# Head attention: turning the row maxima with a Vector-engine block transpose, and splitting the value product into column halves between the score matmuls

A Trainium2 kernel in raw Bass, reviewed for correctness before it was run.

## The reference

~~~python
import numpy as np
import jax
import jax.numpy as jnp
def _softmax(x, axis=-1):
    return jax.nn.softmax(x, axis=axis)
def _gelu(x):
    return jax.nn.gelu(x, approximate=True)
def _silu(x):
    return jax.nn.silu(x)
def _sigmoid(x):
    return jax.nn.sigmoid(x)
def _layernorm(x, axis=-1, eps=1e-05):
    m = jnp.mean(x, axis=axis, keepdims=True)
    v = jnp.var(x, axis=axis, keepdims=True)
    return (x - m) / jnp.sqrt(v + eps)
def _scatter_add(tgt, idx, src, axis=0):
    return tgt.at[idx].add(src)
def _segment_sum(src, seg, n):
    return jax.ops.segment_sum(src, seg, n)
kernel_name = 'mk_prb_d1_jaxref_r4_27c7b6'
def setup_inputs(seed: int=0):
    np.random.seed(seed)
    _w = jnp.asarray
    def _L0_attn_setup():
        import jax, jax.numpy as jnp
        import numpy as np
        B, S, D = (4, 512, 256)
        key = jax.random.key(seed)
        k1, k2 = jax.random.split(key)
        x = jax.random.normal(k1, (B, S, D), dtype=jnp.float32)
        W = jax.random.normal(k2, (2 * D, D), dtype=jnp.float32) * 0.02
        return {'x': x, 'W': W}
    _L0_attn_in = _L0_attn_setup()
    def _L0_ffn_setup():
        import jax, jax.numpy as jnp
        import numpy as np
        D = 256
        H = 16
        DH = D // H
        DC = D // 4
        HID = 512
        G = 2
        EPG = 4
        E = G * EPG
        TOPK = 2
        EPS = 1e-06
        B, T = (2, 512)
        def _rope_sincos(t, dh):
            inv_freq = 1.0 / 10000.0 ** (jnp.arange(0, dh, 2, dtype=jnp.float32) / dh)
            ang = jnp.arange(t, dtype=jnp.float32)[:, None] * inv_freq[None, :]
            return (jnp.sin(ang), jnp.cos(ang))
        def _apply_rope(x, sin, cos):
            x1 = x[..., ::2]
            x2 = x[..., 1::2]
            r = jnp.stack([x1 * cos - x2 * sin, x1 * sin + x2 * cos], axis=-1)
            return r.reshape(x.shape)
        def _swiglu(x):
            a, b = jnp.split(x, 2, axis=-1)
            return jax.nn.silu(a) * b
        def _rmsnorm(x, w):
            return x * jax.lax.rsqrt(jnp.mean(x * x, axis=-1, keepdims=True) + EPS) * w
        key = jax.random.key(seed)
        ks = jax.random.split(key, 14)
        s = 0.02
        return {'src': jax.random.normal(ks[0], (B, T, D), jnp.float32), 'Wq': jax.random.normal(ks[1], (D, D), jnp.float32) * s, 'Wk_c': jax.random.normal(ks[2], (D, DC), jnp.float32) * s, 'Wv_c': jax.random.normal(ks[3], (D, DC), jnp.float32) * s, 'Wk': jax.random.normal(ks[4], (DC, D), jnp.float32) * s, 'Wv': jax.random.normal(ks[5], (DC, D), jnp.float32) * s, 'Wo': jax.random.normal(ks[6], (D, D), jnp.float32) * s, 'W_shared_in': jax.random.normal(ks[7], (D, 2 * HID), jnp.float32) * s, 'W_shared_out': jax.random.normal(ks[8], (HID, D), jnp.float32) * s, 'W1_shared': jax.random.normal(ks[9], (D, 2 * HID), jnp.float32) * s, 'W2_experts': jax.random.normal(ks[10], (E, HID, D), jnp.float32) * s, 'Wg_gate': jax.random.normal(ks[11], (D, G), jnp.float32) * s, 'We_gate': jax.random.normal(ks[12], (D, E), jnp.float32) * s, 'group_bias': jnp.zeros((G,), jnp.float32), 'expert_bias': jnp.zeros((E,), jnp.float32), 'norm1_w': jnp.ones((D,), jnp.float32), 'norm2_w': jnp.ones((D,), jnp.float32)}
    _L0_ffn_in = _L0_ffn_setup()
    _d = {'L0_attn_x': _L0_attn_in['x'], 'L0_attn_W': _L0_attn_in['W'], 'L0_ffn_Wq': _L0_ffn_in['Wq'], 'L0_ffn_Wk_c': _L0_ffn_in['Wk_c'], 'L0_ffn_Wv_c': _L0_ffn_in['Wv_c'], 'L0_ffn_Wk': _L0_ffn_in['Wk'], 'L0_ffn_Wv': _L0_ffn_in['Wv'], 'L0_ffn_Wo': _L0_ffn_in['Wo'], 'L0_ffn_W_shared_in': _L0_ffn_in['W_shared_in'], 'L0_ffn_W_shared_out': _L0_ffn_in['W_shared_out'], 'L0_ffn_W1_shared': _L0_ffn_in['W1_shared'], 'L0_ffn_W2_experts': _L0_ffn_in['W2_experts'], 'L0_ffn_Wg_gate': _L0_ffn_in['Wg_gate'], 'L0_ffn_We_gate': _L0_ffn_in['We_gate'], 'L0_ffn_group_bias': _L0_ffn_in['group_bias'], 'L0_ffn_expert_bias': _L0_ffn_in['expert_bias'], 'L0_ffn_norm1_w': _L0_ffn_in['norm1_w'], 'L0_ffn_norm2_w': _L0_ffn_in['norm2_w']}
    _x0 = _d['L0_attn_x']
    _d['L0_attn_x'] = jax.random.normal(jax.random.fold_in(jax.random.key(seed), 1), (4, 1024, 256), dtype=_x0.dtype)
    del _x0
    return _d
def reference(L0_attn_x, L0_attn_W, L0_ffn_Wq, L0_ffn_Wk_c, L0_ffn_Wv_c, L0_ffn_Wk, L0_ffn_Wv, L0_ffn_Wo, L0_ffn_W_shared_in, L0_ffn_W_shared_out, L0_ffn_W1_shared, L0_ffn_W2_experts, L0_ffn_Wg_gate, L0_ffn_We_gate, L0_ffn_group_bias, L0_ffn_expert_bias, L0_ffn_norm1_w, L0_ffn_norm2_w):
    def _L0_attn_ref(x, W):
        import jax, jax.numpy as jnp
        import numpy as np
        B, S, D = (4, 512, 256)
        d = x.shape[-1]
        kv = x @ W.T
        K, V = (kv[..., :d], kv[..., d:])
        n = x.shape[-2]
        causal = jnp.tril(jnp.ones((n, n), dtype=bool))
        mask = jnp.where(causal, jnp.float32(0.0), -jnp.inf).astype(x.dtype)
        scores = jnp.einsum('bqd,bkd->bqk', x, K) + mask
        attn = jax.nn.softmax(scores, axis=-1)
        return x + jnp.einsum('bqk,bkd->bqd', attn, V)
    def _L0_ffn_ref(src, Wq, Wk_c, Wv_c, Wk, Wv, Wo, W_shared_in, W_shared_out, W1_shared, W2_experts, Wg_gate, We_gate, group_bias, expert_bias, norm1_w, norm2_w):
        import jax, jax.numpy as jnp
        import numpy as np
        D = 256
        H = 16
        DH = D // H
        DC = D // 4
        HID = 512
        G = 2
        EPG = 4
        E = G * EPG
        TOPK = 2
        EPS = 1e-06
        B, T = (2, 512)
        def _rope_sincos(t, dh):
            inv_freq = 1.0 / 10000.0 ** (jnp.arange(0, dh, 2, dtype=jnp.float32) / dh)
            ang = jnp.arange(t, dtype=jnp.float32)[:, None] * inv_freq[None, :]
            return (jnp.sin(ang), jnp.cos(ang))
        def _apply_rope(x, sin, cos):
            x1 = x[..., ::2]
            x2 = x[..., 1::2]
            r = jnp.stack([x1 * cos - x2 * sin, x1 * sin + x2 * cos], axis=-1)
            return r.reshape(x.shape)
        def _swiglu(x):
            a, b = jnp.split(x, 2, axis=-1)
            return jax.nn.silu(a) * b
        def _rmsnorm(x, w):
            return x * jax.lax.rsqrt(jnp.mean(x * x, axis=-1, keepdims=True) + EPS) * w
        Bb, Tt, C = src.shape
        q = (src @ Wq).reshape(Bb, Tt, H, DH).transpose(0, 2, 1, 3)
        k = (src @ Wk_c @ Wk).reshape(Bb, Tt, H, DH).transpose(0, 2, 1, 3)
        v = (src @ Wv_c @ Wv).reshape(Bb, Tt, H, DH).transpose(0, 2, 1, 3)
        sin, cos = _rope_sincos(Tt, DH)
        q = _apply_rope(q, sin, cos)
        k = _apply_rope(k, sin, cos)
        attn = jnp.einsum('bhqd,bhkd->bhqk', q, k) / np.sqrt(DH).astype(np.float32)
        attn = jax.nn.softmax(attn, axis=-1)
        sa = jnp.einsum('bhqk,bhkd->bhqd', attn, v)
        sa = sa.transpose(0, 2, 1, 3).reshape(Bb, Tt, C) @ Wo
        x = _rmsnorm(src + sa, norm1_w)
        S = Bb * Tt
        flat = x.reshape(S, C)
        shared = _swiglu(flat @ W_shared_in) @ W_shared_out
        g_probs = jax.nn.softmax(flat @ Wg_gate + group_bias, -1)
        g_idx = jnp.argmax(g_probs, axis=-1)
        e_logits = flat @ We_gate + expert_bias
        e_group = jnp.arange(E) // EPG
        in_group = e_group[None, :] == g_idx[:, None]
        e_probs = jax.nn.softmax(jnp.where(in_group, e_logits, -jnp.inf), -1)
        g_prob = jnp.take_along_axis(g_probs, g_idx[:, None], axis=1)
        p_expert = e_probs * g_prob
        topv, topi = jax.lax.top_k(p_expert, TOPK)
        w = jnp.zeros((S, E), flat.dtype).at[jnp.arange(S)[:, None], topi].set(topv)
        h = _swiglu(flat @ W1_shared)
        routed = jnp.zeros_like(shared)
        for e in range(E):
            routed = routed + h @ W2_experts[e] * w[:, e:e + 1]
        out = x + (shared + routed).reshape(Bb, Tt, C)
        return _rmsnorm(out, norm2_w)
    x = L0_attn_x
    xn = _layernorm(x, axis=-1)
    x = x + _L0_attn_ref(xn, L0_attn_W) + _L0_ffn_ref(xn, L0_ffn_Wq, L0_ffn_Wk_c, L0_ffn_Wv_c, L0_ffn_Wk, L0_ffn_Wv, L0_ffn_Wo, L0_ffn_W_shared_in, L0_ffn_W_shared_out, L0_ffn_W1_shared, L0_ffn_W2_experts, L0_ffn_Wg_gate, L0_ffn_We_gate, L0_ffn_group_bias, L0_ffn_expert_bias, L0_ffn_norm1_w, L0_ffn_norm2_w)
    return x
_drawn_inputs = setup_inputs
def setup_inputs(seed=0):
    import zlib
    import numpy as np
    out = dict(_drawn_inputs(seed))
    spreads = {'L0_ffn_group_bias': (0.0, 0.8),
     'L0_ffn_expert_bias': (0.0, 0.8),
     'L0_ffn_norm1_w': (1.0, 0.2),
     'L0_ffn_norm2_w': (1.0, 0.2)}
    factors = {'L0_ffn_Wq': 8.0,
     'L0_ffn_Wk_c': 8.0,
     'L0_ffn_Wv_c': 8.0,
     'L0_ffn_Wk': 8.0,
     'L0_ffn_Wv': 8.0,
     'L0_ffn_Wo': 8.0,
     'L0_ffn_W_shared_in': 6.492,
     'L0_ffn_W_shared_out': 6.516,
     'L0_ffn_W1_shared': 8.0,
     'L0_ffn_W2_experts': 8.0,
     'L0_ffn_Wg_gate': 8.0,
     'L0_ffn_We_gate': 8.0}
    for name, (base, spread) in spreads.items():
        noise = np.random.default_rng([zlib.crc32(name.encode()), seed]).standard_normal(out[name].shape)
        drawn = base * np.exp(spread * noise) if base else spread * noise
        out[name] = jnp.asarray(drawn.astype(out[name].dtype))
    for name, factor in factors.items():
        out[name] = (out[name] * factor).astype(out[name].dtype)
    return out
~~~

## The kernel before

This version passed the check below.

Parts that the change does not touch are left out, as marked.

~~~python
import concourse.bass as bass
from concourse import mybir
from contextlib import ExitStack, contextmanager
import itertools
import math
F32 = mybir.dt.float32
BF16 = mybir.dt.bfloat16
F32R = mybir.dt.float32r
ACT = mybir.ActivationFunctionType
ALU = mybir.AluOpType
AX = mybir.AxisListType
P = 128
B, S, D = 4, 1024, 256
N = B * S
CH = 512
NCH = N // CH
TPC = CH // P
KD = D // P
H, DH = 16, 16
GH = 4
NG = H // GH
VW = 2 * DH
HID, E = 512, 8
EPG = 4
KH = HID // P
GATES = 2 + E
ROW = D + E + 1
DC = D // 4
QT = S // P
LN_EPS, RMS_EPS = 1e-5, 1e-6
MASKED = -3.0e38
HI, LO = 0, 1
PASSES = ((HI, HI), (HI, LO), (LO, HI))
QTERM = (HI, HI, LO)
KTERM = (HI, LO, HI)
NT = len(QTERM)
DOTS = NT * DH
SHIFT = 2
ROWS = DOTS + SHIFT
SIDES = 2
SIDE_AT = P // SIDES
PAIRS = GH // SIDES
@contextmanager
def stage_semaphores(nc):
    taken = []
    def take(name):
        taken.append(nc.alloc_semaphore(name))
        return taken[-1]
    yield take
    nc.clear_and_free_semaphores(taken)
    nc.all_engine_barrier()
class Waits:
    def __init__(self, sp, passed):
        self.sp, self.passed = sp, passed
    def ge(self, sem, value):
        self.sp.wait_ge(sem, value)
        self.sp.sem_inc(self.passed, 1)
class HeadInputs:
    RING = 3
    AHEAD = RING - 1
    LOADS = 2 * NT * SIDES
    PLACE = PAIRS * S * 4
    def __init__(self, nc, ctx, q_d, k_d, vh_d):
# ... lines 64 to 66 left out
        self.base, self.all = base, ctx.enter_context(nc.sbuf_tensor("h_place", [P, 2 * self.AHEAD * PAIRS * S], F32))
# ... lines 68 to 73 left out
        self.values = ctx.enter_context(nc.sbuf_tensor("h_values", [P, QT, GH, DH], F32))
        for r in range(self.AHEAD):
            self.add_values(nc, ctx)
    def add_values(self, nc, ctx):
        self.vh.append(ctx.enter_context(nc.sbuf_tensor(f"h_v{len(self.vh)}", [P, QT, GH, VW], F32)))
    def add_set(self, nc, ctx):
        for name, sets in (("h_q", self.q6), ("h_k", self.k6)):
            sets.append(ctx.enter_context(nc.sbuf_tensor(f"{name}{len(sets)}", [P, PAIRS, S], F32R)))
# ... lines 82 to 90 left out
    def load(self, eng, n, signal):
        q_d, k_d, _ = self.dram
        t0, h0, r = (n // NG) * S, (n % NG) * GH, n % self.RING
        for t in range(NT):
            for dst, src, term in ((self.q6, q_d, QTERM[t]), (self.k6, k_d, KTERM[t])):
                theirs = src[term, h0 * DH:(h0 + GH) * DH, t0:t0 + S]\
                    .rearrange("(p g d) t -> g d p t", g=SIDES, d=DH)
                for g in range(SIDES):
                    row = g * SIDE_AT + t * DH
                    eng.dma_start(dst[r][row:row + DH, :, :].bitcast(F32), theirs[g]).then_inc(signal, 16)
    def load_values(self, eng, n, signal):
        t0, h0 = (n // NG) * S, (n % NG) * GH
# ... lines 103 to 107 left out
class Turning:
    LINKS = 5
    STORES = 4
    def __init__(self, nc, ctx, sem, heads, q_d, k_d):
        sb = lambda name, shape, dt=F32: ctx.enter_context(nc.sbuf_tensor(name, shape, dt))
# ... lines 113 to 123 left out
    def high(self, act, it, s):
        act.wait_ge(self.rot_done[s], it + 1)
        act.wait_ge(self.parts_stored[s], it * self.STORES * 16)
        self.nc.scalar.activation(self.parts[s][:, HI, :, :], self.rot[:, :, :], ACT.Copy).then_inc(self.hi_done[s], 1)
    def partners(self, s):
        for half in range(2):
# ... lines 130 to 155 left out
def project(nc, sem, x, w_kv_t, w_q, w_kc, w_vc, w_k, w_v, rope_cos, rope_sin,
            xn_d, xnT_d, kaT_d, va_d, vh_d, causal, turning):
    with ExitStack() as ctx:
        sb = lambda name, shape, dt=F32: ctx.enter_context(nc.sbuf_tensor(name, shape, dt))
# ... lines 160 to 182 left out
        ps = [ctx.enter_context(nc.psum_tensor(f"p_ps{i}", [P, 2, CH], F32)) for i in range(4)]
        T, KA, VA, Q, KVC, K, V = range(7)
        BANKS = {T: 0, KVC: 1, KA: 2, VA: 3, Q: 0, K: 1, V: 2}
# ... lines 186 to 200 left out
        LINKS = 3
        TURNS = NCH // 2
# ... lines 203 to 215 left out
        CAUSAL_FROM = NCH - 2
        passed = sem("p_passed")
        with nc.Block() as block:
            @block.gpsimd
            def _(pool):
                causal.constants(pool)
                pool.wait_ge(tables, 32)
                def sine(it, s):
                    for half in range(2):
                        pool.wait_ge(sw_done[s], it * 2 + half + 1)
                        for j in range(half * KD, (half + 1) * KD):
                            last = nc.gpsimd.tensor_tensor(swap[:, j, :], swap[:, j, :], sin[:, s, :], ALU.mult)
                        last.then_inc(sin_done[s], 1)
                def slot(it, s, c):
                    if exists(c, -1):
# ... lines 231 to 233 left out
            def _(sp):
                wait = Waits(sp, passed)
                rows = lambda a, t0: a[bass.ds(t0, CH), :].rearrange("(j p) d -> p j d", p=P)
                cols = lambda a, t0: a[:, bass.ds(t0, CH)].rearrange("(m p) t -> p m t", p=P)
# ... lines 238 to 240 left out
                def store_norm(it, s):
                    t0 = (it * 2 + s) * CH
                    wait.ge(xn_done[s], it + 1)
                    sp.dma_start(rows(xn_d, t0), xn[s][:, :, :]).then_inc(st["xn"][s], 16)
                def store_causal(it, s):
                    t0 = (it * 2 + s) * CH
                    wait.ge(taken[T][s], it + 1)
                    sp.dma_start(cols(xnT_d, t0), xnT[s][:, :, :]).then_inc(st["xnT"][s], 16)
                    wait.ge(taken[KA][s], it + 1)
                    sp.dma_start(cols(kaT_d, t0), kaT[s][:, :, :]).then_inc(st["kaT"][s], 16)
                    wait.ge(taken[VA][s], it + 1)
                    sp.dma_start(rows(va_d, t0), va[s][:, :, :]).then_inc(st["va"][s], 16)
                def store_values(it, s):
                    t0 = (it * 2 + s) * CH
                    wait.ge(taken[V][s], it + 1)
                    sp.dma_start(rows(vh_d, t0), vh[s][:, :, :]).then_inc(st["vh"][s], 16)
                def store_parts(it, s):
                    t0 = (it * 2 + s) * CH
                    wait.ge(lo_done[s], it + 1)
                    turning.store(sp, t0, s, st["parts"][s])
                def slot(it, s, c):
# ... lines 262 to 339 left out
            def _(dve):
# ... lines 341 to 356 left out
                def norm(it, s):
# ... lines 358 to 365 left out
                    ins.then_inc(xn_done[s], 1)
                def turn(it, s, before):
                    dve.wait_ge(taken[Q][s], it + 1)
                    dve.wait_ge(taken[K][s], it + 1)
# ... lines 370 to 373 left out
                    turning.partners(s)
                def turned(it, s):
                    for half in range(2):
                        at = slice(half * KD, (half + 1) * KD)
# ... lines 378 to 380 left out
                def low(it, s):
                    dve.wait_ge(hi_done[s], it + 1)
                    nc.vector.tensor_tensor(parts[s][:, LO, :, :], rot[:, :, :], parts[s][:, HI, :, :].bitcast(F32),
                                            ALU.subtract).then_inc(lo_done[s], 1)
                def slot(it, s, c):
                    if exists(c, 1):
# ... lines 387 to 456 left out
class CausalInputs:
    LOADS = 2
    CONSTS = 4
    def __init__(self, nc, ctx, sem, xnT_d, kaT_d, va_d, x):
        self.nc = nc
        self.turned, self.by_rows = (xnT_d, kaT_d), (va_d, x)
        self.ident = ctx.enter_context(nc.sbuf_tensor("c_ident", [P, P], F32))
        self.mask = ctx.enter_context(nc.sbuf_tensor("c_mask", [P, P], F32))
# ... lines 465 to 476 left out
    def add_set(self, nc, ctx):
        s = len(self.sets)
        sb = lambda name, shape: ctx.enter_context(nc.sbuf_tensor(f"{name}{s}", shape, F32))
# ... lines 480 to 489 left out
def causal_attention(nc, sem, inputs, ya_d, heads, turning):
    with ExitStack() as ctx:
        sb = lambda name, shape, dt=F32: ctx.enter_context(nc.sbuf_tensor(name, shape, dt))
# ... lines 493 to 504 left out
        sc = [ctx.enter_context(nc.psum_tensor(f"a_sc{i}", [P, S], F32)) for i in range(2)]
        tp = [ctx.enter_context(nc.psum_tensor(f"a_tp{i}", [P, 4, P], F32)) for i in range(2)]
        out = [ctx.enter_context(nc.psum_tensor(f"a_out{i}", [P, CH], F32)) for i in range(2)]
# ... lines 508 to 530 left out
        U = B * QT
        ORDER = [t for i in range(QT // 2) for t in (QT - 1 - i, i)]
        where = lambda u: (u // QT, ORDER[u % QT])
        PIECES = 2
        SPLIT_AT = 4
        GROUPS = [[(g, min(4, i + 1 - g)) for g in range(0, i + 1, 4)] for i in range(QT)]
        FIRST = [sum(len(GROUPS[where(v)[1]]) for v in range(u)) for u in range(U)]
        piece = lambda n: slice(n * QT // PIECES, (n + 1) * QT // PIECES)
        with nc.Block() as block:
# ... lines 540 to 629 left out
            def _(act):
# ... lines 631 to 643 left out
                for u in range(U):
# ... lines 645 to 648 left out
                    nc.scalar.activation(probs[u % 2][:, 0:(i + 1) * P], sc[u % 2][:, 0:(i + 1) * P], ACT.Exp,
                                         bias=negm[u % 2][:, :], accum_out=rowsum[u % 2][:, :])\
                        .then_inc(exp_done[u % 2], 1)
                    if u >= 2:
                        act.wait_ge(mixed[u % 2], u // 2)
                    for g, (first, count) in enumerate(GROUPS[i]):
                        f = FIRST[u] + g
                        act.wait_ge(turned[f % 2], f // 2 + 1)
                        nc.scalar.activation(pT[u % 2][HI][:, first:first + count, :], tp[f % 2][:, 0:count, :],
                                             ACT.Copy).then_inc(turned_rounded[f % 2], 1)
# ... lines 659 to 668 left out
            def _(dve):
                def maximum(u):
                    _, i = where(u)
                    dve.wait_ge(scored[u % 2], u // 2 + 1)
# ... lines 673 to 675 left out
                    nc.vector.tensor_reduce(negm[u % 2][:, :], sc[u % 2][:, 0:(i + 1) * P], AX.X, ALU.max,
                                            negate=True).then_inc(max_done[u % 2], 1)
                def finish(u):
                    b, i = where(u)
# ... lines 680 to 692 left out
                turning.partners(1)
                dve.wait_ge(inputs.const_set, CausalInputs.CONSTS)
                maximum(0)
                maximum(1)
                for u in range(U):
                    b, i = where(u)
                    dve.wait_ge(exp_done[u % 2], u // 2 + 1)
                    if u >= 2:
                        dve.wait_ge(ya_done[u % 2], u // 2)
# ... lines 702 to 719 left out
class FeedForwardWeights:
    def __init__(self, nc, ctx, w_o, ws_in, ws_out, w1, w2, w_g, w_e, b_g, b_e, n1_w, n2_w):
        sb = lambda name, shape, dt=F32: ctx.enter_context(nc.sbuf_tensor(name, shape, dt))
# ... lines 723 to 741 left out
class Chunk:
    def __init__(self, nc, ctx, ot_d, xn_d):
        sb = lambda name, shape: ctx.enter_context(nc.sbuf_tensor(name, shape, F32))
# ... lines 745 to 749 left out
    VALUES = 4 * KD * 16
    def load_values(self, eng, c, signal):
        for m in range(KD):
            for g in range(2):
# ... lines 754 to 756 left out
                eng.dma_start(self.val[at, m, :], src[:, 0:DH, :]).then_inc(signal, 16)
                eng.dma_start(self.tot[at, m, :], src[:, DH:VW, :]).then_inc(signal, 16)
    def load_xn(self, eng, c, signal):
        eng.dma_start(self.xn[:, :, :], self.dram[1][bass.ds(c * CH, CH), :].rearrange("(j p) d -> p j d", p=P))\
# ... lines 761 to 787 left out
class Routing:
    SA = KH
    CONSTS = 12
    SENDS = TPC * 16
    WT, TOKEN = D, D + E
    def __init__(self, nc, ctx, heads, ffw, chunk, xs_d):
        sem = ctx.enter_context(stage_semaphores(nc))
        sb = lambda name, shape, dt: ctx.enter_context(nc.sbuf_tensor(name, shape, dt))
# ... lines 796 to 806 left out
        R = GATES
# ... lines 808 to 840 left out
    def constants(self, pool):
        gp, done = self.nc.gpsimd, self.const_set
        ident, earlier = self.ident, self.earlier
        gp.memset(ident, 0.0).then_inc(done, 1)
        gp.memset(self.before[:, 0, :], 1.0).then_inc(done, 1)
        gp.memset(earlier, 1.0).then_inc(done, 1)
# ... lines 847 to 851 left out
        gp.affine_select(out=ident, in_=ident, compare_op=ALU.not_equal, fill=1.0,
                         base=0, pattern=[[-1, P]], channel_multiplier=1).then_inc(done, 1)
        b2 = self.before[:, 0, :].rearrange("p (e j) -> p e j", j=E)
        gp.affine_select(out=b2, in_=b2, compare_op=ALU.is_gt, fill=0.0,
                         base=0, pattern=[[1, E], [-1, E]], channel_multiplier=0).then_inc(done, 1)
        gp.affine_select(out=earlier, in_=earlier, compare_op=ALU.is_gt, fill=0.0,
                         base=0, pattern=[[1, P]], channel_multiplier=-1).then_inc(done, 1)
        iota = lambda out, step, base, by: gp.iota(out, pattern=[[step, TPC]], base=base, channel_multiplier=by,
                                                   allow_small_or_imprecise_dtypes=True)
# ... lines 861 to 871 left out
    def out_projection(self, pe, c, fills, tiles):
# ... lines 873 to 881 left out
        if tiles[-1] == TPC - 1:
            ins.then_inc(fills.made, 1)
    def turn(self, pe, key, fills, src):
        pe.wait_ge(*fills.emptied(key))
        ps = fills.buffer(key)
# ... lines 887 to 954 left out
    def route(self, dve, c, fills):
# ... lines 956 to 965 left out
        v.tensor_tensor(groups(exs), groups(lg), emax[:, :, :].unsqueeze(3).broadcast_to([P, TPC, 2, EPG]),
                        ALU.subtract).then_inc(self.logits, 1)
    def flag(self, dve, c):
        v, gp, flags = self.nc.vector, self.gp, self.flags
# ... lines 970 to 1030 left out
def head_attention(nc, inputs, ot_d, ffw, chunk, routing):
    with ExitStack() as ctx:
        sb = lambda name, shape, dt=F32: ctx.enter_context(nc.sbuf_tensor(name, shape, dt))
        sem = ctx.enter_context(stage_semaphores(nc))
        sems = lambda name, n: [sem(f"{name}{i}") for i in range(n)]
        RING = HeadInputs.RING
        AHEAD = HeadInputs.AHEAD
        LOADS = HeadInputs.LOADS
        STEPS = B * NG
        NQ = S // CH
        UNITS = NQ * QT
        FILLS = UNITS * GH
        ITEMS = PAIRS * QT * NQ
        PER = ITEMS // UNITS
        BANKS = 3
        LEAD = 4
        HELD = PER
        PR = 2
        TILES = GH * QT
        inputs.add_set(nc, ctx)
        q6, k6, vh = inputs.q6, inputs.k6, inputs.vh
        probs = [sb(f"h_p{i}", [P, GH, CH]) for i in range(PR)]
        outT = [sb(f"h_o{i}", [P, CH]) for i in range(NQ)]
        room = Room(chunk.saT[:, :, :].rearrange("p k t -> p (k t)"), 0, KD * CH)
        ident = room.take(P)
        halfmax = [room.take(ITEMS, SIDES) for i in range(2)]
        negm = room.take(TILES)
        mparts = sb("h_mparts", [TILES, SHIFT, P], F32R)
        sk = [ctx.enter_context(nc.psum_tensor(f"h_sk{i}", [P, CH], F32)) for i in range(BANKS)]
        sq = [ctx.enter_context(nc.psum_tensor(f"h_sq{i}", [P, SIDES, CH], F32)) for i in range(2)]
        spread_banks = [s[:, :] for s in sk] + [sq[0][:, g, :] for g in range(SIDES)]
        LAST = (STEPS - 1) * FILLS
        bank_at = lambda f: f % BANKS if f < LAST else (f - LAST + LAST % BANKS) % len(spread_banks)
        latest, before = {}, []
        for f in range(STEPS * FILLS):
            before.append(latest.get(bank_at(f)))
            latest[bank_at(f)] = f
        po = ctx.enter_context(nc.psum_tensor("h_po", [P, CH], F32))
        const_set = sem("h_const_set")
        ones_set = sem("h_ones_set")
        loaded = sems("h_loaded", RING)
        shifted = sems("h_shifted", RING)
        scored = sem("h_scored")
        exp_done = sem("h_exp_done")
        pv_done = sem("h_pv_done")
        out_taken = sem("h_out_taken")
        stored = sems("h_stored", NQ)
        sq_made = sem("h_sq_made")
        sq_free = sems("h_sq_free", 2)
        max_done = sem("h_max_done")
        m_rounded = sem("h_m_rounded")
        piece = chunk.xn[:, :, :].rearrange("p j d -> p (j d)")
        assert KH * D == 2 * HID == TPC * D
        piece_in = sem("h_piece_in")
        values_in = sem("h_values_in")
        spread = sem("h_spread")
        first_made = sem("h_first_made")
        first_free = sem("h_first_free")
        first = Fills(sq[1:], first_made, [first_free], [(key, 0) for key in ("WO", "XT", "GATE", "RANK")])
        others_in = sem("h_others_in")
        rounded = sem("h_rounded")
        rests_done = sem("h_rests_done")
        def item_slot(n, m):
            return n * ITEMS + m + max(0, n - 1 + (n >= 1 and m >= HELD))
        def turn_slot(n):
            return (n + 1) * ITEMS + n + (HELD if n + 1 < STEPS else 0)
        ROOT_AT, TURN_AT, GATES_AT, EXP_AT, COUNT_AT = 8, 10, 11, 14, 15
        loads_of = lambda n: (n // RING + 1) * LOADS * 16
        shifts_of = lambda n: (n // RING + 1) * SIDES * SHIFT * 16
        passed = sem("h_passed")
        with nc.Block() as block:
            @block.gpsimd
            def _(pool):
                inputs.set_ones(nc.gpsimd, RING - 1, ones_set)
                pool.wait_ge(ones_set, SIDES)
                nc.gpsimd.memset(ident, 0.0).then_inc(const_set, 1)
                pool.wait_ge(const_set, 1)
                nc.gpsimd.affine_select(out=ident, in_=ident, compare_op=ALU.not_equal, fill=1.0,
                                        base=0, pattern=[[-1, P]], channel_multiplier=1).then_inc(const_set, 1)
                nc.gpsimd.memset(vh[RING - 1][:, :, :, :].rearrange("p j h w -> p (j h w)"), 1.0)\
                    .then_inc(ones_set, 1)
                pool.wait_ge(ones_set, SIDES + 1)
                def spread_values(n):
                    pool.wait_ge(values_in, (n - AHEAD + 1) * 16)
                    if n >= RING:
                        pool.wait_ge(pv_done, (n - RING + 1) * UNITS)
                    nc.gpsimd.tensor_copy(inputs.places(n % RING), inputs.values[:, :, :, :]).then_inc(spread, 1)
                for dst, src in ffw.transfers:
                    pool.dma_start(dst, src).then_inc(others_in, 16)
                next_step = AHEAD
                for n, (src, (hi, lo)) in enumerate(ffw.pieces):
# ... lines 1122 to 1124 left out
                    pool.wait_ge(piece_in, n * 16 + 16)
                    nc.gpsimd.tensor_copy(hi, whole).then_inc(rounded, 1)
                    pool.wait_ge(rounded, n + 1)
                    nc.gpsimd.tensor_tensor(lo, whole, hi.bitcast(F32), ALU.subtract).then_inc(rests_done, 1)
                    if n % 6 == 1 and next_step < RING + 1:
                        spread_values(next_step)
                        next_step += 1
                for n in range(next_step, STEPS):
                    spread_values(n)
                pool.wait_ge(pv_done, (STEPS - AHEAD) * UNITS)
                routing.constants(pool)
                routing.send(pool, 0)
# ... lines 1137 to 1139 left out
            def _(sp):
                wait = Waits(sp, passed)
                def load(n):
                    r = n % RING
                    if n >= RING:
                        wait.ge(pv_done, (n - RING + 1) * UNITS)
                    else:
                        wait.ge(ones_set, SIDES)
                    inputs.load(sp, n, loaded[r])
                    if n > AHEAD:
                        wait.ge(spread, n - AHEAD)
                    inputs.load_values(sp, n, values_in)
                def shift(n):
                    r, slot = n % RING, turn_slot(n)
                    wait.ge(sq_free[slot % 2], slot // 2 + 1)
                    for g in range(SIDES):
                        for j in range(SHIFT):
                            row = g * SIDE_AT + DOTS + j
                            sp.dma_start(q6[r][row:row + 1, :, :].rearrange("o p t -> o (p t)").bitcast(F32),
                                         mparts[g * PAIRS * QT:(g + 1) * PAIRS * QT, j, :].bitcast(F32))\
                                .then_inc(shifted[r], 16)
                load(AHEAD)
                shift(0)
                for n in range(STEPS):
                    if n == STEPS - 2:
                        for c in range(NQ):
                            sp.wait_ge(stored[c], (n - 1) * 16)
# ... lines 1167 to 1178 left out
            def _(pe):
                def item(n, m):
                    p, i, half = m // (QT * NQ), m // NQ % QT, m % NQ
                    r, slot = n % RING, item_slot(n, m)
                    if m == 0 and n >= AHEAD:
                        pe.wait_ge(loaded[r], loads_of(n) if n % RING >= AHEAD else loads_of(n) - LOADS * 16)
                    pe.wait_ge(sq_free[slot % 2], slot // 2)
                    for g in range(SIDES):
                        at = slice(g * SIDE_AT, g * SIDE_AT + DOTS)
                        ins = nc.tensor.matmul(sq[slot % 2][:, g, :], q6[r][at, p, i * P:(i + 1) * P],
                                               k6[r][at, p, half * CH:(half + 1) * CH], start=True, stop=True)
                    ins.then_inc(sq_made, 1)
                def turn_maxima(n):
                    slot = turn_slot(n)
                    pe.wait_ge(max_done, n + 1)
                    pe.wait_ge(sq_free[slot % 2], slot // 2)
                    nc.tensor.transpose(sq[slot % 2][0:TILES, 0, 0:P], negm, ident).then_inc(sq_made, 1)
                def score(n, w, p):
                    c, j = divmod(w, QT)
                    r, f = n % RING, n * FILLS + w * GH + p * SIDES
                    if w == 0 and p == 0:
                        pe.wait_ge(shifted[r], shifts_of(n))
                    emptied = [before[f + g] for g in range(SIDES) if before[f + g] is not None]
                    if emptied:
                        pe.wait_ge(exp_done, max(emptied) + 1)
                    for g in range(SIDES):
                        at = slice(g * SIDE_AT, g * SIDE_AT + ROWS)
                        ins = nc.tensor.matmul(spread_banks[bank_at(f + g)], k6[r][at, p, j * P:(j + 1) * P],
                                               q6[r][at, p, c * CH:(c + 1) * CH], start=True, stop=True)
                    ins.then_inc(scored, 1)
                def mix(n, w):
                    c, j = divmod(w, QT)
                    u = n * UNITS + w
                    if j == 0:
                        pe.wait_ge(out_taken, n * NQ + c)
                    if w == 0 and n >= AHEAD:
                        pe.wait_ge(spread, n - AHEAD + 1)
                    pe.wait_ge(exp_done, (u + 1) * GH)
                    for h in range(GH):
                        ins = nc.tensor.matmul(po[h * VW:(h + 1) * VW, :], vh[n % RING][:, j, h, :],
                                               probs[u % PR][:, h, :], start=j == 0, stop=j == QT - 1)
                    ins.then_inc(pv_done, 1)
                def first_way(w):
                    if w == 1:
                        pe.wait_ge(routing.const_set, Routing.CONSTS)
                    if 1 <= w <= TPC:
                        routing.out_projection(pe, 0, first, [w - 1])
                    if w == TURN_AT:
                        routing.turn_tokens(pe, 0, first)
                    if w == GATES_AT:
                        routing.gates(pe, 0, first)
                    if w == COUNT_AT:
                        routing.count(pe, 0, first)
                for m in range(ITEMS):
                    item(0, m)
                for m in range(HELD):
                    item(1, m)
                pe.wait_ge(const_set, 2)
                turn_maxima(0)
                for m in range(HELD, LEAD * PER):
                    item(1, m)
                for u in range(STEPS * UNITS + 1):
                    n, w = divmod(u, UNITS)
                    ahead = [divmod(u * PER + ITEMS + LEAD * PER + b, ITEMS) for b in range(PER)]
                    if n < STEPS:
                        score(n, w, 0)
                    if ahead[0][1] == HELD and ahead[0][0] <= STEPS:
                        turn_maxima(ahead[0][0] - 1)
                    for coming in ahead:
                        if coming[0] < STEPS:
                            item(*coming)
                    if n < STEPS:
                        score(n, w, 1)
                    if u:
                        mix(*divmod(u - 1, UNITS))
                    if n == STEPS - 1:
                        first_way(w)
            @block.scalar
            def _(act):
                def fill(f):
                    u, h = divmod(f, GH)
                    if h == 0 and u >= PR:
                        act.wait_ge(pv_done, u - PR + 1)
                    act.wait_ge(scored, f // SIDES + 1)
                    nc.scalar.activation(probs[u % PR][:, h, :], spread_banks[bank_at(f)], ACT.Exp,
                                         scale=DH ** -0.5).then_inc(exp_done, 1)
                def take_out(n, c):
                    act.wait_ge(pv_done, n * UNITS + (c + 1) * QT)
                    if n:
                        act.wait_ge(stored[c], n * 16)
                    nc.scalar.activation(outT[c][:, :], po[:, :], ACT.Copy).then_inc(out_taken, 1)
                def store(n, c):
                    act.wait_ge(out_taken, n * NQ + c + 1)
                    act.dma_start(ot_d[n, :, c * CH:(c + 1) * CH], outT[c][:, :]).then_inc(stored[c], 16)
                TAKE = GH + 1
                HALF = QT * GH
                for f in range(STEPS * FILLS + TAKE + 1):
                    if f < STEPS * FILLS:
                        fill(f)
                    if f == LAST + ROOT_AT * GH:
                        routing.root(act, 0)
# ... lines 1280 to 1285 left out
                for c in range(NQ):
                    act.wait_ge(stored[c], STEPS * 16)
            @block.vector
            def _(dve):
                def maximum(n, m):
                    slot = item_slot(n, m)
                    dve.wait_ge(sq_made, slot + 1)
                    nc.vector.tensor_reduce(halfmax[n % 2][:, m, :], sq[slot % 2][:, :, :], AX.X, ALU.max)\
                        .then_inc(sq_free[slot % 2], 1)
                def larger(n):
                    for last in (item_slot(n, ITEMS - 2), item_slot(n, ITEMS - 1)):
                        dve.wait_ge(sq_free[last % 2], last // 2 + 1)
                    nc.vector.tensor_reduce(negm.rearrange("p (g t) -> p t g", g=SIDES),
                                            halfmax[n % 2][:, :, :].rearrange("p (t a) g -> p t g a", a=NQ),
                                            AX.X, ALU.max, negate=True).then_inc(max_done, 1)
                def round_maxima(n):
                    slot = turn_slot(n)
                    dve.wait_ge(sq_made, slot + 1)
                    if n:
                        dve.wait_ge(shifted[(n - 1) % RING], shifts_of(n - 1))
                    nc.vector.tensor_copy(mparts[:, HI, :], sq[slot % 2][0:TILES, 0, 0:P]).then_inc(m_rounded, 1)
                def rest_of_maxima(n):
                    slot = turn_slot(n)
                    dve.wait_ge(m_rounded, n + 1)
                    nc.vector.tensor_tensor(mparts[:, LO, :], sq[slot % 2][0:TILES, 0, 0:P],
                                            mparts[:, HI, :].bitcast(F32), ALU.subtract)\
                        .then_inc(sq_free[slot % 2], 1)
                for n in range(STEPS + 1):
                    for m in range(ITEMS):
                        if n < STEPS:
                            maximum(n, m)
                        if n and m == HELD - 1:
                            round_maxima(n - 1)
                            rest_of_maxima(n - 1)
                    if n < STEPS:
                        larger(n)
                for q in range(Routing.SA):
                    routing.head(dve, 0, q)
                routing.residual(dve, 0, first)
                routing.squares(dve, 0)
                routing.normalise(dve, 0)
                routing.take_turned(dve, 0, first)
# ... lines 1328 to 1333 left out
def feed_forward(nc, inputs, heads, ya_d, ffw, routing, out):
    with ExitStack() as ctx:
        sb = lambda name, shape, dt=F32: ctx.enter_context(nc.sbuf_tensor(name, shape, dt))
# ... lines 1337 to 1357 left out
        pair = [ctx.enter_context(nc.psum_tensor(f"f_pair{i}", [P, 2, CH], F32)) for i in range(2)]
        ob = [ctx.enter_context(nc.psum_tensor(f"f_ob{i}", [P, CH], F32)) for i in range(4)]
# ... lines 1360 to 1390 left out
        ROOTS_AT, TURN_AT, GATES_AT = 2, 5, 6
        fills = Fills(pair, sem("f_made"), sems("f_free"), order())
        PAIRS_OUT = EPG // 2
        OUTS = (TPC + 1) * PAIRS_OUT + TPC
# ... lines 1395 to 1398 left out
        with nc.Block() as block:
            @block.gpsimd
            def _(pool):
                def whole_ya(c):
                    pool.wait_ge(routing.xn_in, (c + 1) * 16)
                    pool.wait_ge(ya_in, (c + 1) * 16)
                    nc.gpsimd.tensor_tensor(ya, ya, xn[:, :, :], ALU.add).then_inc(ya_whole, 1)
                def low_parts(c, f):
                    pool.wait_ge(h_rounded, c * (2 * KH) + f + 1)
                    nc.gpsimd.tensor_tensor(h[LO][:, f, :], whole[f % 2], h[HI][:, f, :].bitcast(F32),
                                            ALU.subtract).then_inc(h_split, 1)
                def copy_meeting(c):
                    pool.wait_ge(routing.picked, c + 1)
# ... lines 1412 to 1438 left out
            def _(sp):
                wait = Waits(sp, passed)
                rows = lambda a, c: a[c * CH:(c + 1) * CH, :].rearrange("(j p) d -> p j d", p=P)
                def load_ya(c):
                    if c:
                        wait.ge(ya_stored, c * 16)
                    sp.dma_start(ya, rows(ya_d, c)).then_inc(ya_in, 16)
                def store_ya(c):
                    wait.ge(ya_whole, c + 1)
                    sp.dma_start(rows(out, c), ya).then_inc(ya_stored, 16)
                load_ya(0)
                for c in range(-1, NCH - 1):
                    if c >= 0:
                        wait.ge(*fills.released(("WO", c + 1)))
                        wait.ge(routing.sent, (c + 2) * Routing.SENDS)
                        if c:
                            wait.ge(added, c * TPC * 16)
                        routing.load_sorted(sp, c + 1)
                    store_ya(c + 1)
# ... lines 1458 to 1460 left out
                    if c + 3 < NCH:
                        wait.ge(routing.sa_done, (c + 3) * Routing.SA)
                        inputs.load_values(sp, c + 3, routing.values_in)
                sp.wait_ge(ya_stored, NCH * 16)
# ... lines 1465 to 1534 left out
            def _(act):
                def take_sorted(c):
                    key = ("XS", c)
                    act.wait_ge(*fills.filled(key))
                    nc.scalar.activation(x1p[HI][:, :, :], fills.buffer(key)[:, :, :], ACT.Copy).then_inc(xs_rounded, 1)
                def first_part(c, f):
                    act.wait_ge(*fills.released((f, c)))
                    nc.scalar.activation(h[HI][:, f, :], whole[f % 2], ACT.Copy).then_inc(h_rounded, 1)
                def hidden(c, f):
                    key = (f, c)
                    act.wait_ge(*fills.filled(key))
                    if c or f >= 2:
                        act.wait_ge(*fills.released((f - 2, c) if f >= 2 else (f - 2 + 2 * KH, c - 1)))
                    nc.scalar.activation(sil[f % 2], fills.buffer(key)[:, 0, :], ACT.Silu).then_inc(sil_done[f % 2], 1)
                    if f:
# ... lines 1550 to 1581 left out
            def _(dve):
                link = lambda ins: routing.link(dve, ins)
                def split_sorted(c):
                    key = ("XS", c)
                    dve.wait_ge(xs_rounded, c + 1)
                    nc.vector.tensor_tensor(x1p[LO][:, :, :], fills.buffer(key)[:, :, :], x1p[HI][:, :, :].bitcast(F32),
                                            ALU.subtract).then_inc(fills.free_of(key), 1)
                def gate_hidden(c, f):
                    key = (f, c)
                    dve.wait_ge(sil_done[f % 2], c * KH + f // 2 + 1)
                    if max(f - 1, 0) + c * (2 * KH):
                        dve.wait_ge(h_split, max(f - 1, 0) + c * (2 * KH))
                    nc.vector.tensor_tensor(whole[f % 2], sil[f % 2], fills.buffer(key)[:, 1, :], ALU.mult)\
                        .then_inc(fills.free_of(key), 1)
# ... lines 1596 to 1682 left out
def layer(nc, x, w_kv_t, w_q, w_kc, w_vc, w_k, w_v, w_o, ws_in, ws_out, w1, w2, w_g, w_e, b_g, b_e, n1_w, n2_w,
          rope_cos, rope_sin, out):
    dram = lambda name, shape, dt=F32: nc.dram_tensor(name, shape, dt, kind="Internal").ap()
# ... lines 1686 to 1719 left out
_INS = ["L0_attn_x", "L0_attn_W", "L0_ffn_Wq", "L0_ffn_Wk_c", "L0_ffn_Wv_c", "L0_ffn_Wk", "L0_ffn_Wv", "L0_ffn_Wo",
        "L0_ffn_W_shared_in", "L0_ffn_W_shared_out", "L0_ffn_W1_shared", "L0_ffn_W2_experts", "L0_ffn_Wg_gate",
        "L0_ffn_We_gate", "L0_ffn_group_bias", "L0_ffn_expert_bias", "L0_ffn_norm1_w", "L0_ffn_norm2_w"]
def kernel(**inputs):
# ... lines 1724 to 1732 left out
    args = [nc.dram_tensor(n, a.shape, mybir.dt.from_np(a.dtype), kind="ExternalInput").ap()
            for n, a in arrays.items()]
    out = nc.dram_tensor("out_dram", (B, S, D), F32, kind="ExternalOutput").ap()
# ... lines 1736 to 1739 left out
~~~

## The change

The per-query maxima used to be turned on the tensor engine, which needed an identity matrix and a slot in the `sq` score banks. Now the Vector engine transposes `negm` in 32×32 blocks, splits the result into a rounded part and a rest in `mparts`, and the sync engine sends each block to the shift rows of `q6` with its own DMAs. With the turn slot gone, score items are numbered plainly, the lead grows to five units, and each unit's value product, except at the last key tile of a half, is issued as two column halves interleaved with the two score pairs. The output is also taken one fill earlier, to match the new tensor-engine order.

~~~diff
--- before.py
+++ after.py
@@ -39,8 +39,10 @@
 ROWS = DOTS + SHIFT
 SIDES = 2
 SIDE_AT = P // SIDES
 PAIRS = GH // SIDES
+BLOCK = 32
+SQUARES = P // BLOCK
 @contextmanager
 def stage_semaphores(nc):
     taken = []
     def take(name):
@@ -1041,22 +1043,24 @@
         UNITS = NQ * QT
         FILLS = UNITS * GH
         ITEMS = PAIRS * QT * NQ
         PER = ITEMS // UNITS
+        PARTS = PAIRS
+        assert PER == PARTS
         BANKS = 3
-        LEAD = 4
-        HELD = PER
+        LEAD = 5
         PR = 2
         TILES = GH * QT
         inputs.add_set(nc, ctx)
         q6, k6, vh = inputs.q6, inputs.k6, inputs.vh
         probs = [sb(f"h_p{i}", [P, GH, CH]) for i in range(PR)]
         outT = [sb(f"h_o{i}", [P, CH]) for i in range(NQ)]
         room = Room(chunk.saT[:, :, :].rearrange("p k t -> p (k t)"), 0, KD * CH)
-        ident = room.take(P)
         halfmax = [room.take(ITEMS, SIDES) for i in range(2)]
         negm = room.take(TILES)
-        mparts = sb("h_mparts", [TILES, SHIFT, P], F32R)
+        assert TILES == BLOCK
+        turned = room.take(BLOCK)
+        mparts = sb("h_mparts", [P, SHIFT, BLOCK], F32R)
         sk = [ctx.enter_context(nc.psum_tensor(f"h_sk{i}", [P, CH], F32)) for i in range(BANKS)]
         sq = [ctx.enter_context(nc.psum_tensor(f"h_sq{i}", [P, SIDES, CH], F32)) for i in range(2)]
         spread_banks = [s[:, :] for s in sk] + [sq[0][:, g, :] for g in range(SIDES)]
         LAST = (STEPS - 1) * FILLS
@@ -1065,9 +1069,8 @@
         for f in range(STEPS * FILLS):
             before.append(latest.get(bank_at(f)))
             latest[bank_at(f)] = f
         po = ctx.enter_context(nc.psum_tensor("h_po", [P, CH], F32))
-        const_set = sem("h_const_set")
         ones_set = sem("h_ones_set")
         loaded = sems("h_loaded", RING)
         shifted = sems("h_shifted", RING)
         scored = sem("h_scored")
@@ -1077,9 +1080,11 @@
         stored = sems("h_stored", NQ)
         sq_made = sem("h_sq_made")
         sq_free = sems("h_sq_free", 2)
         max_done = sem("h_max_done")
+        m_turned = sem("h_m_turned")
         m_rounded = sem("h_m_rounded")
+        m_split = sem("h_m_split")
         piece = chunk.xn[:, :, :].rearrange("p j d -> p (j d)")
         assert KH * D == 2 * HID == TPC * D
         piece_in = sem("h_piece_in")
         values_in = sem("h_values_in")
@@ -1090,24 +1095,18 @@
         others_in = sem("h_others_in")
         rounded = sem("h_rounded")
         rests_done = sem("h_rests_done")
         def item_slot(n, m):
-            return n * ITEMS + m + max(0, n - 1 + (n >= 1 and m >= HELD))
-        def turn_slot(n):
-            return (n + 1) * ITEMS + n + (HELD if n + 1 < STEPS else 0)
+            return n * ITEMS + m
         ROOT_AT, TURN_AT, GATES_AT, EXP_AT, COUNT_AT = 8, 10, 11, 14, 15
         loads_of = lambda n: (n // RING + 1) * LOADS * 16
-        shifts_of = lambda n: (n // RING + 1) * SIDES * SHIFT * 16
+        shifts_of = lambda n: (n // RING + 1) * SIDES * SHIFT * SQUARES * 16
         passed = sem("h_passed")
         with nc.Block() as block:
             @block.gpsimd
             def _(pool):
                 inputs.set_ones(nc.gpsimd, RING - 1, ones_set)
                 pool.wait_ge(ones_set, SIDES)
-                nc.gpsimd.memset(ident, 0.0).then_inc(const_set, 1)
-                pool.wait_ge(const_set, 1)
-                nc.gpsimd.affine_select(out=ident, in_=ident, compare_op=ALU.not_equal, fill=1.0,
-                                        base=0, pattern=[[-1, P]], channel_multiplier=1).then_inc(const_set, 1)
                 nc.gpsimd.memset(vh[RING - 1][:, :, :, :].rearrange("p j h w -> p (j h w)"), 1.0)\
                     .then_inc(ones_set, 1)
                 pool.wait_ge(ones_set, SIDES + 1)
                 def spread_values(n):
@@ -1149,16 +1148,18 @@
                     if n > AHEAD:
                         wait.ge(spread, n - AHEAD)
                     inputs.load_values(sp, n, values_in)
                 def shift(n):
-                    r, slot = n % RING, turn_slot(n)
-                    wait.ge(sq_free[slot % 2], slot // 2 + 1)
-                    for g in range(SIDES):
-                        for j in range(SHIFT):
-                            row = g * SIDE_AT + DOTS + j
-                            sp.dma_start(q6[r][row:row + 1, :, :].rearrange("o p t -> o (p t)").bitcast(F32),
-                                         mparts[g * PAIRS * QT:(g + 1) * PAIRS * QT, j, :].bitcast(F32))\
-                                .then_inc(shifted[r], 16)
+                    r = n % RING
+                    wait.ge(m_split, n + 1)
+                    for b in range(SQUARES):
+                        for g in range(SIDES):
+                            for j in range(SHIFT):
+                                row = g * SIDE_AT + DOTS + j
+                                at = b * BLOCK + g * PAIRS * QT
+                                queries = q6[r][row:row + 1, :, :].rearrange("o p (i b q) -> o (p i) b q", b=SQUARES, q=BLOCK)
+                                sp.dma_start(queries[:, :, b, :].bitcast(F32), mparts[at:at + PAIRS * QT, j, :].bitcast(F32))\
+                                    .then_inc(shifted[r], 16)
                 load(AHEAD)
                 shift(0)
                 for n in range(STEPS):
                     if n == STEPS - 2:
@@ -1187,13 +1188,8 @@
                         at = slice(g * SIDE_AT, g * SIDE_AT + DOTS)
                         ins = nc.tensor.matmul(sq[slot % 2][:, g, :], q6[r][at, p, i * P:(i + 1) * P],
                                                k6[r][at, p, half * CH:(half + 1) * CH], start=True, stop=True)
                     ins.then_inc(sq_made, 1)
-                def turn_maxima(n):
-                    slot = turn_slot(n)
-                    pe.wait_ge(max_done, n + 1)
-                    pe.wait_ge(sq_free[slot % 2], slot // 2)
-                    nc.tensor.transpose(sq[slot % 2][0:TILES, 0, 0:P], negm, ident).then_inc(sq_made, 1)
                 def score(n, w, p):
                     c, j = divmod(w, QT)
                     r, f = n % RING, n * FILLS + w * GH + p * SIDES
                     if w == 0 and p == 0:
@@ -1205,20 +1201,26 @@
                         at = slice(g * SIDE_AT, g * SIDE_AT + ROWS)
                         ins = nc.tensor.matmul(spread_banks[bank_at(f + g)], k6[r][at, p, j * P:(j + 1) * P],
                                                q6[r][at, p, c * CH:(c + 1) * CH], start=True, stop=True)
                     ins.then_inc(scored, 1)
-                def mix(n, w):
+                def mix(n, w, part):
                     c, j = divmod(w, QT)
-                    u = n * UNITS + w
-                    if j == 0:
-                        pe.wait_ge(out_taken, n * NQ + c)
-                    if w == 0 and n >= AHEAD:
-                        pe.wait_ge(spread, n - AHEAD + 1)
-                    pe.wait_ge(exp_done, (u + 1) * GH)
+                    u, last = n * UNITS + w, j == QT - 1
+                    if part == 0:
+                        if j == 0:
+                            pe.wait_ge(out_taken, n * NQ + c)
+                        if w == 0 and n >= AHEAD:
+                            pe.wait_ge(spread, n - AHEAD + 1)
+                        if last:
+                            return
+                    if part == 0 or last:
+                        pe.wait_ge(exp_done, (u + 1) * GH)
+                    at = slice(0, CH) if last else slice(part * CH // PARTS, (part + 1) * CH // PARTS)
                     for h in range(GH):
-                        ins = nc.tensor.matmul(po[h * VW:(h + 1) * VW, :], vh[n % RING][:, j, h, :],
-                                               probs[u % PR][:, h, :], start=j == 0, stop=j == QT - 1)
-                    ins.then_inc(pv_done, 1)
+                        ins = nc.tensor.matmul(po[h * VW:(h + 1) * VW, at], vh[n % RING][:, j, h, :],
+                                               probs[u % PR][:, h, at], start=j == 0 and part == 0, stop=last)
+                    if part == PARTS - 1:
+                        ins.then_inc(pv_done, 1)
                 def first_way(w):
                     if w == 1:
                         pe.wait_ge(routing.const_set, Routing.CONSTS)
                     if 1 <= w <= TPC:
@@ -1230,28 +1232,20 @@
                     if w == COUNT_AT:
                         routing.count(pe, 0, first)
                 for m in range(ITEMS):
                     item(0, m)
-                for m in range(HELD):
-                    item(1, m)
-                pe.wait_ge(const_set, 2)
-                turn_maxima(0)
-                for m in range(HELD, LEAD * PER):
+                for m in range(LEAD * PER):
                     item(1, m)
                 for u in range(STEPS * UNITS + 1):
                     n, w = divmod(u, UNITS)
                     ahead = [divmod(u * PER + ITEMS + LEAD * PER + b, ITEMS) for b in range(PER)]
-                    if n < STEPS:
-                        score(n, w, 0)
-                    if ahead[0][1] == HELD and ahead[0][0] <= STEPS:
-                        turn_maxima(ahead[0][0] - 1)
-                    for coming in ahead:
+                    for part, coming in enumerate(ahead):
+                        if n < STEPS:
+                            score(n, w, part)
                         if coming[0] < STEPS:
                             item(*coming)
-                    if n < STEPS:
-                        score(n, w, 1)
-                    if u:
-                        mix(*divmod(u - 1, UNITS))
+                        if u:
+                            mix(*divmod(u - 1, UNITS), part)
                     if n == STEPS - 1:
                         first_way(w)
             @block.scalar
             def _(act):
@@ -1269,9 +1263,9 @@
                     nc.scalar.activation(outT[c][:, :], po[:, :], ACT.Copy).then_inc(out_taken, 1)
                 def store(n, c):
                     act.wait_ge(out_taken, n * NQ + c + 1)
                     act.dma_start(ot_d[n, :, c * CH:(c + 1) * CH], outT[c][:, :]).then_inc(stored[c], 16)
-                TAKE = GH + 1
+                TAKE = GH
                 HALF = QT * GH
                 for f in range(STEPS * FILLS + TAKE + 1):
                     if f < STEPS * FILLS:
                         fill(f)
@@ -1297,29 +1291,23 @@
                         dve.wait_ge(sq_free[last % 2], last // 2 + 1)
                     nc.vector.tensor_reduce(negm.rearrange("p (g t) -> p t g", g=SIDES),
                                             halfmax[n % 2][:, :, :].rearrange("p (t a) g -> p t g a", a=NQ),
                                             AX.X, ALU.max, negate=True).then_inc(max_done, 1)
-                def round_maxima(n):
-                    slot = turn_slot(n)
-                    dve.wait_ge(sq_made, slot + 1)
+                def turn(n):
+                    dve.wait_ge(max_done, n + 1)
+                    nc.vector.transpose(turned, negm).then_inc(m_turned, 1)
+                    dve.wait_ge(m_turned, n + 1)
                     if n:
                         dve.wait_ge(shifted[(n - 1) % RING], shifts_of(n - 1))
-                    nc.vector.tensor_copy(mparts[:, HI, :], sq[slot % 2][0:TILES, 0, 0:P]).then_inc(m_rounded, 1)
-                def rest_of_maxima(n):
-                    slot = turn_slot(n)
+                    nc.vector.tensor_copy(mparts[:, HI, :], turned).then_inc(m_rounded, 1)
                     dve.wait_ge(m_rounded, n + 1)
-                    nc.vector.tensor_tensor(mparts[:, LO, :], sq[slot % 2][0:TILES, 0, 0:P],
-                                            mparts[:, HI, :].bitcast(F32), ALU.subtract)\
-                        .then_inc(sq_free[slot % 2], 1)
-                for n in range(STEPS + 1):
+                    nc.vector.tensor_tensor(mparts[:, LO, :], turned, mparts[:, HI, :].bitcast(F32),
+                                            ALU.subtract).then_inc(m_split, 1)
+                for n in range(STEPS):
                     for m in range(ITEMS):
-                        if n < STEPS:
-                            maximum(n, m)
-                        if n and m == HELD - 1:
-                            round_maxima(n - 1)
-                            rest_of_maxima(n - 1)
-                    if n < STEPS:
-                        larger(n)
+                        maximum(n, m)
+                    larger(n)
+                    turn(n)
                 for q in range(Routing.SA):
                     routing.head(dve, 0, q)
                 routing.residual(dve, 0, first)
                 routing.squares(dve, 0)
~~~

## The check

The check is the build for the chip, then a run in the instruction-level simulator with its race detector on. The run must end, and the outputs must be finite and agree with the reference within bounds. The ways it can end:

A. it passes
B. a data race: two accesses to the same memory (SBUF, PSUM or DRAM) that nothing orders, a PSUM bank conflict among them
C. a semaphore race: a wait that different increments can meet, or an increment or clear that is not ordered with a wait and can change what the wait sees
D. deadlock or hang: instructions wait on each other for ever, whether the build finds the cycle, the simulator stops, or the run times out
E. NaN or inf turns up in an output or on the way
F. wrong values: finite, but they differ from the reference by more than the check allows
G. a read of memory that was never written or still holds another tile's data, or an access out of bounds
H. the build refuses the kernel: no space, an operand or instruction that the hardware rules do not allow, or a check of the builder such as low-precision accumulation
I. the chip stops the program with an error

## The review, before the run

**PSUM accumulation in `po` (changed flags).** With j = 0, part 0 issues `start=j == 0 and part == 0` for each h. Each h writes its own 32-partition quadrant, columns 0–255. On trn2 the skill page on PSUM says a starting matmul clears the written bits of the whole 2 KiB bank on the quadrants it writes. Part 1 (columns 256–511, no start) therefore finds clear bits and overwrites. A start on part 1 would have wiped part 0's bits, and the code avoids that. For j = 1..6 both halves add. At j = 7 part 0 returns early and part 1 runs all 512 columns with `stop=last`. Every column gets eight contributions. Safe if the simulator's zero region is the whole bank.

**`pv_done`, `probs`, `vh`.** There is one `pv_done` increment per unit, on part 1, after both halves in tensor-engine order. `fill` reuses `probs[u % PR]` after `pv_done >= u - PR + 1`, so neither half is still reading. The final iteration, u = 256, runs `mix(15, 15, 1)`, for 256 increments in all.

**Deadlock, PE against ACT.** Let U be the first unit of a new half.
- `mix(U, 0)` now waits for `out_taken` before `score(U+1, 1)` is issued, so `take_out` must precede fill 4U+6.
- `take_out` itself needs `mix(U-1, 1)`, which follows `score(U, 1)` and so needs only fill 4U.
- The loop bound `STEPS * FILLS + TAKE + 1` puts the last take no later than 4U+TAKE = 4U+4, inside that window. The condition itself is in lines left out.
- The last step's five-bank rotation only loosens the score waits.

**Item slots.** `item_slot = 32n + m`, so parity counts match `sq_free[slot % 2] >= slot // 2` and `sq_made >= slot + 1`. Before the loop come (0, 0..31) and (1, 0..9). The loop starts at 2·0+32+10 = 42, which is (1, 10), with no gap or repeat. Item (n+1, 31) falls at unit 16n+10, well before `score(n+1, 0, 0)` needs its shift.

**The turn.**
- `negm` column is g·16 + p·8 + i. After the block transpose, `turned[32b + g·16 + p·8 + i, q]` is the maximum of query 128i + 32b + q.
- The destination `"o p (i b q) -> o (p i) b q"` merges, since 8·128 = 1024, and lands at exactly those queries.
- Four blocks × 16 × 32 = 2048 elements fill each row. The shapes [1,16,32] and [16,32] agree in size; the old [1,2048] against [16,128] was accepted.
- `shifts_of` counts 2·2·4 = 16 DMAs of 16, as issued.

**Vector chain.** Read-after-write steps wait on `max_done`, `m_turned` and `m_rounded`. `mparts` is rewritten only after `shifted[(n-1) % RING]`. That wait is already met, because late items of step n follow `score(n-1, 0, 0)`, which itself waited on that shift. `larger(n+1)` rewrites `negm` after `m_turned`. `turned` is rewritten at n+1 after the chain `m_split` → shift → `shifted` → score → items → `sq_made`.

**Shift DMAs in flight together.** Four DMAs write interleaved 32-column strips of one row. They are disjoint byte for byte. `cols(xnT_d, t0)` already stores strided, interleaved ranges with different semaphores.

**Last step reusing `sq`.** `spread_banks` 3 and 4 and `first` take the `sq` tensors with no direct wait on `sq_free`. `larger(15)` waits for both parities, then `m_split`, shift and `shifted` gate the first score. Ordered.

**Space and operands.** `mparts` shrinks to 256 bytes per partition and the `room` total shrinks. Net one more semaphore. Both inputs of the subtract start at partition 0. The visible users of `ident` and `const_set` were all removed.

**Least trusted place.** After `turn(15)`, the subtract reads `turned`, which lies inside `chunk.saT`. `routing.head(dve, 0, q)` then appears to write `saT`, with no wait on `m_split` on the Vector queue. This is only a write after an earlier read on one in-order engine, whose next operation starts after the pipe empties. It fails only if the detector demands a semaphore there and `head` has no link of its own first. Second is the builder's acceptance of an fp32 `nc.vector.transpose` on [128, 32]; both dimensions are multiples of 32.

Chances: A 80%, B 7%, C 2%, D 3%, E 1%, F 3%, G 1%, H 3%, I 0%.

Forecast: A

## The result

The version passed the check. It also gave the right result on a Trainium2 chip.

## Why

The check passed and the chip gave the right result. No run with a part left out is shown, so the account below rests on the code, and the slips named are not run.

**Accumulation in `po`.** For each h, the one clearing matmul of a half is `start=j == 0 and part == 0`, on columns 0–255 of that head's 32-partition quadrant. It clears the written bits of the whole bank there, so part 1 finds clear bits on columns 256–511 and overwrites. Parts 0 and 1 add for j = 1 to 6, and j = 7 adds all 512 columns at once after `if last: return` skips part 0. Each column gets eight contributions. With plain `start=j == 0`, part 1 would clear the bits that part 0 had just set. On a chip the next part 0 would then overwrite, and columns 0–255 would lose their first key tile: finite wrong values.

**Output hand-over.** On the tensor engine, `mix(U, 0)` for the first unit U of a half comes before `score(U+1, 1)` in code order and waits on `out_taken`. On the scalar engine, fill 4U+6 needs that later score. The take must therefore precede fill 4U+6. `mix(U-1, 1)`, which the take needs, follows `score(U, 1)`, and that score needs no fill later than 4U. A take placed after fill 4U+6 would close a cycle: `mix(U, 0)` waiting for the take, and the fill ahead of the take waiting for a score behind `mix(U, 0)`. The exact condition for the take is in lines left out. On the bound in `range(STEPS * FILLS + TAKE + 1)`, the old `TAKE` of five would also have stayed inside the window.

**Slots.** Without the turn slot, `return n * ITEMS + m` keeps strict parity: the waits `slot // 2` on the tensor engine and `slot + 1` on the Vector engine match the increments. Leaving the old turn-slot term in `item_slot` with no transpose to fill it would make the Vector engine wait for `sq_made` values that come late or never.

**The turned maxima.** Block b of `turned` holds, at partition 32b + g·16 + p·8 + i and column q, the value of query 128i + 32b + q. The pattern `"o p (i b q) -> o (p i) b q"`, indexed at b, names exactly those queries, and `at = b * BLOCK + g * PAIRS * QT` names the matching partitions.

**Shift counts.** `shift` issues 4·2·2 = 16 DMAs of 16, and `shifts_of` carries `SQUARES`. Without that factor the first `score` of a step could read `q6` while most strips were still in flight.

**Reuse on the Vector queue.** `max_done`, `m_turned` and `m_rounded` guard the reads after writes. `mparts` is rewritten only after `shifts_of(n - 1)`. `turned` is rewritten after a longer path: `m_split`, the shift DMAs, `shifted`, `score(n, 0, 0)`, the later items of step n+1, `sq_made`. That path exists because item (n+1, 31) is issued at unit 16n+10, after the first score of step n. A lead long enough to put all of step n+1's items before that score would remove that path, but not the wait on `max_done`, whose increment follows the earlier reads of `turned` on the Vector queue.

**Unsettled.** Whether `routing.head` touches `saT`, where `turned` and `negm` lie, and what it waits on first, is in lines left out. The detector accepted it; which line, if any, orders it cannot be read here.

## On a chip

A simulator pass leaves open whether silicon clears the written bits over the same bank and quadrants as the simulator; the skill page on PSUM says a mistake there gives wrong numbers without an error. The chip run shown gave the right result, which covers the split accumulation for that run; nothing shown speaks of other runs or timings.

## The review in hindsight

The forecast was right. The step that decided it was the reading of `start=j == 0 and part == 0` against the bank-wide clear, followed by the eight-contribution count and the check that j = 7 runs whole in part 1. The query index worked out through the block transpose and the item slots counted from index 42 closed two other risks.

Two supports are weaker than they read. The `saT` suspicion was eased with "whose next operation starts after the pipe empties". The skill page on VectorE says that a next operation that is not held starts earlier, so that clause orders nothing by itself. The lines that would settle it are left out, and the review rightly named the place as the least trusted. The comparison of the shift strips with `cols(xnT_d, t0)` is an analogy with DRAM stores; the disjointness of the strips, also stated, is the real ground.

## What to carry to other kernels

When a matmul's output is split into column pieces of one PSUM bank whose accumulation groups are open at once, let only the first piece issued on each quadrant clear the written bits, and count the contributions to every column. When a transpose is replaced by a block-wise one, follow a general element's index (not just element 0, which a wrong order can leave in place) from source to destination, and recount the semaphore targets from the new number of DMAs. When work on an in-order engine is interleaved more finely, recheck each wait that now stands ahead of an instruction its partner needs.
